# Two-layer transformer with windowed, distance-decay and linear attention and expert routing

A Trainium2 kernel in raw Bass, and a series of changes to it. Each change is traced through the code, then its result is given.

The kernel keeps the residual stream in `X` and each layer's update in `U`, both in SBUF, and runs a series of phases in which `pe`, `act`, `dve` and `pool` each execute their own program. `phase_end` drains an engine and makes it wait for the other three, so phases do not overlap. A `tr_*` phase normalises four chunks of 512 columns and transposes them for the attention, feed-forward or expert phase that follows. Inside a phase the engines hand tiles and the eight PSUM banks `B[0]` to `B[7]` to each other through counting semaphores whose thresholds grow with the chunk, batch or head index. In the linear-attention phase (`la_*`) the gate is formed as the reciprocal of one plus an exponential, with the exponent's input clamped at -80.

## The inputs

The reference program's inputs, by name, type and shape:

~~~text
L0_attn_x: float32 [8, 256, 128]
L0_attn_qkv_w: float32 [384, 128]
L0_attn_qkv_b: float32 [384]
L0_attn_out_w: float32 [128, 128]
L0_attn_out_b: float32 [128]
L0_attn_decay_alpha: float32 [16]
L0_ffn_wqkv: float32 [2, 128, 1536]
L0_ffn_q_scale: float32 [2, 64]
L0_ffn_k_scale: float32 [2, 64]
L0_ffn_wo: float32 [2, 512, 128]
L0_ffn_ln_g: float32 [2, 128]
L0_ffn_ln_b: float32 [2, 128]
L0_ffn_w1: float32 [2, 128, 682]
L0_ffn_b1: float32 [2, 682]
L0_ffn_w2: float32 [2, 341, 128]
L0_ffn_b2: float32 [2, 128]
L1_attn_w_qkv: float32 [128, 384]
L1_attn_b_qkv: float32 [384]
L1_attn_w_gate: float32 [128, 128]
L1_attn_b_gate: float32 [128]
L1_attn_w_proj: float32 [128, 128]
L1_attn_b_proj: float32 [128]
L1_attn_ln_g: float32 [128]
L1_attn_ln_b: float32 [128]
L1_ffn_Ws1: float32 [128, 512]
L1_ffn_bs1: float32 [512]
L1_ffn_Ws2: float32 [256, 128]
L1_ffn_bs2: float32 [128]
L1_ffn_We1: float32 [12, 128, 768]
L1_ffn_be1: float32 [12, 768]
L1_ffn_We2: float32 [12, 384, 128]
L1_ffn_be2: float32 [12, 128]
L1_ffn_Wr: float32 [128, 12]
L1_ffn_br: float32 [12]
~~~

## The kernel

This version passes the check below. Parts that the changes do not touch are left out, as marked.

~~~python
from contextlib import ExitStack
from types import SimpleNamespace
import concourse.bass as bass
import numpy as np
from concourse import mybir
F32 = mybir.dt.float32
U32 = mybir.dt.uint32
ALU = mybir.AluOpType
ACT = mybir.ActivationFunctionType
AX_X = mybir.AxisListType.X
P = 128
D = 128
NBATCH, SEQ = 8, 256
NT = NBATCH * SEQ // P
CH = 512
NCH = NT * P // CH
CT = CH // P
DEPTH, LH, LD, WIN = 2, 8, 64, 64
INNER = LH * LD
HID = int(D * 4 * 2 / 3)
HCH = [(0, 128), (128, 128), (256, HID - 256)]
QK_SCALE = 8.0
AH, AD = 16, 8
E, HS, HR, TAU = 12, 2 * D, 3 * D, 1.5
NEG = -1e25
LN_EPS, DEN_EPS = 1e-5, 1e-6
ARENA = 18432
V_BE1, V_BS1, V_B1, V_LG, V_LB, V_QKVB, V_LQKVB, V_LGATE, V_LNG, V_LNB, V_N = (
    0, 72, 76, 88, 90, 92, 95, 98, 99, 100, 101)
SEMS = """
ld_first ld_vec ld_rows ld_late ld_w1 ld_e0 ld_e1 vec_zero vec_ps vec_ready wt_ps wt_ready zeros_set tab_ready
ph_pe ph_act ph_dve ph_pool x_new stats_raw stats_ready rs_var rs_ready ln_done ln_ps ln_T u_copied
hT_ready q_ps k_ps v_ps sq_done rq_ab rk_ab qr_ready kadd_ready ss_raw ss_ready rn_ready rn_self kr_ready qT_ps qT_ready
kT_ps kT_ready v_ready sim_ready mx_ready smax_ready exp_done rden_ready probs_ready pT_ps pT_ready pv_done o_ready
y_ps x1_done
w1_free h_ps m_stats m_raw m_var m_rs hn_ready hnT_ps hT2_ready up_ps gelu_done act_ready dn_ps x1b_ready x2_ready xT_ps
xT_done x2_copied
ustg_ready aq_ps av_ps aq_ready av_ready a_qm a_sim a_mx a_max a_exp a_rd a_prob a_Tps a_Tready a_pv a_o a_yps a_out vm_ready
alpha_ready bias_ready
r_lps r_lsb r_ltps r_max r_idx r_m12 r_e r_w r_wps r_wT r_self s_up s_gelu s_act s_dn s_out e_up e_gelu e_act e_dn e_acc
n_xn n_proj n_min n_exp n_feat n_gexp n_g n_gd n_k n_v n_att n_am n_num n_den n_rec n_o n_oT_ps n_oT n_yps n_out n_fa
out_done fin_x vm_zero rs_self passed
""".split()
def rotary_tables():
    f = np.float32
    half = np.arange(0, LD, 2, dtype=f)
    inv = f(1.0) / np.power(f(10000.0), half / f(LD)).astype(f)
    t = np.arange(SEQ, dtype=f)
    fr = (t[:, None] * inv[None, :]).astype(f)
    fr = np.concatenate([fr, fr], -1)
    base = ((half + f(0.4 * LD)) / f(1.4 * LD)).astype(f)
    power = ((t - SEQ // 2) / f(WIN // 2)).astype(f)
    sc = np.power(base[None, :].astype(f), power[:, None]).astype(f)
    sc = np.concatenate([sc, sc], -1)
    sign = np.concatenate([-np.ones(LD // 2, f), np.ones(LD // 2, f)])
    cos, sin = np.cos(fr).astype(f), np.sin(fr).astype(f) * sign
    tabs = np.stack([cos * sc, sin * sc, cos / sc, sin / sc]).astype(f)
    return np.ascontiguousarray(tabs.reshape(4, 2, P, LD).transpose(2, 0, 1, 3))
# ... lines 59 to 77 left out
def build(nc, a, out, stages=99):
    with ExitStack() as ctx:
        def sb(name, shape, dt=F32):
            return ctx.enter_context(nc.sbuf_tensor(name, shape, dt))
        s = SimpleNamespace(**{n: ctx.enter_context(nc.semaphore(n)) for n in SEMS})
        B = [ctx.enter_context(nc.psum_tensor(f"bank{n}", [P, 512], F32)) for n in range(8)]
        X = sb("X", [P, NT, D])
        U = sb("U", [P, NT, D])
# ... lines 86 to 126 left out
        def cut(start, *shape):
            n = int(np.prod(shape))
            assert start + n <= ARENA
            v = arena[:, start:start + n]
            names = "abc"[:len(shape)]
            if len(shape) > 1:
                sizes = dict(zip(names[1:], shape[1:]))
                v = v.rearrange(f"p ({' '.join(names)}) -> p {' '.join(names)}", **sizes)
            return v
        st6 = sb("st6", [P, CT, 6])
        mv = sb("mv", [P, CT, 2])
        rs = sb("rs", [P, 5, CT])
        stg = sb("stg", [P, CT, D])
        stg_flat = stg[:, :, :].rearrange("p t d -> p (t d)")
        hT = sb("hT", [P, SEQ])
        kT = [cut(n * 2048, 4, 2, SEQ) for n in range(2)]
        qT = [cut(4096 + n * 1024, 4, SEQ) for n in range(2)]
        vv = [cut(6144 + n * 1024, 2, INNER) for n in range(2)]
        rab = cut(8192, 4, INNER)
        sq = cut(10240, 2 * INNER)
        qr = cut(11264, INNER)
# ... lines 148 to 169 left out
        VM_AT = 8192
# ... lines 171 to 187 left out
        xn = sb("xn", [P, CH])
        qf, kf, z0, z1, z2, noT = (cut(2304 + n * CH, CH) for n in range(6))
        vA = cut(5376, CT, D + 1)
        am = [cut(5892 + n * 384, 384) for n in range(2)]
        osb = cut(6660, CT, D)
        ndr = sb("ndr", [P, 2, CT])
        block = ctx.enter_context(nc.Block())
        engines = ("pe", "act", "dve", "pool")
        done = {"pe": s.ph_pe, "act": s.ph_act, "dve": s.ph_dve, "pool": s.ph_pool}
        def phase_end(eng, me, k):
            eng.drain().then_inc(done[me], 1)
            for other in engines:
                if other != me:
                    eng.wait_ge(done[other], k)
            eng.sem_inc(s.passed, 1)
        def wait_apart(eng, sem, count):
            eng.wait_ge(sem, count)
            eng.sem_inc(s.passed, 1)
        def bc(ap, shape):
            return ap.broadcast_to(shape)
        def heads(ap):
            return ap.rearrange("p (h d) -> p h d", h=LH)
        def flipped(ap):
            return ap.rearrange("p (h a d) -> p h a d", h=LH, a=2)[:, :, ::-1, :]
        N_FIRST, N_VEC, N_ROWS, N_LATE = 10, 21, 13, 14
        def setup_sync(sp):
            def row(ap, n):
                return ap.rearrange("(o n) -> o n", o=1).broadcast_to([P, n])
# ... lines 216 to 272 left out
        def setup_pool(pool):
# ... lines 274 to 277 left out
            for z in zeros:
                pool.memset(z, 0.0).then_inc(s.zeros_set, 1)
            pool.memset(mhalf[:, :], -0.5).then_inc(s.zeros_set, 1)
            pool.memset(ebase[:, :], float(np.e)).then_inc(s.zeros_set, 1)
            phase_end(pool, "pool", 1)
# ... lines 283 to 291 left out
        def setup_act(act):
            act.wait_ge(s.ld_rows, 16 * N_ROWS)
            act.wait_ge(s.alpha_ready, 1)
            act.activation(alpha_w[:, 1, :], alpha_w[:, 0, :], ACT.Exp).then_inc(s.alpha_ready, 1)
            act.wait_ge(s.alpha_ready, 2)
            act.activation(alpha_w[:, 2, :], alpha_w[:, 1, :], ACT.Ln, bias=1.0).then_inc(s.alpha_ready, 1)
            phase_end(act, "act", 1)
        def setup_dve(dve):
# ... lines 300 to 306 left out
                    dve.tensor_tensor(rtab[:, l, kind, :, :], rot[:, kind, :, :],
                                      bc(row_.unsqueeze(1), [P, 2, LD]), ALU.mult).then_inc(s.tab_ready, 1)
            dve.wait_ge(s.vec_ps, 1)
            dve.tensor_copy(vec[:, :], B[0][:, 0:V_N]).then_inc(s.vec_ready, 1)
            dve.wait_ge(s.wt_ps, 1)
            dve.tensor_copy(awT[:, :, :].rearrange("p c d -> p (c d)"), B[1][:, :]).then_inc(s.wt_ready, 1)
            dve.wait_ge(s.ld_late, 16 * N_LATE)
            dve.tensor_scalar(br_col[:, 1:2], br_col[:, 0:1], 1.0 / TAU, None, ALU.mult).then_inc(s.vec_ready, 1)
            dve.wait_ge(s.vec_ready, 2)
            dve.tensor_scalar(vec[:, V_QKVB:V_QKVB + 1], vec[:, V_QKVB:V_QKVB + 1], AD ** -0.5, None, ALU.mult)\
                .then_inc(s.vec_ready, 1)
            dve.wait_ge(s.alpha_ready, 3)
            dve.scalar_tensor_tensor(alpha[:, :], alpha[:, :], 0.0, alpha_w[:, 2, :], ALU.max, ALU.add)\
                .then_inc(s.alpha_ready, 1)
            phase_end(dve, "dve", 1)
        def tr_dve(dve, n, coef, ph):
            with dve.Fori(0, NCH) as c:
                k = c + n * NCH
                xc = X[:, bass.ts(c, CT), :]
# ... lines 326 to 335 left out
                m.then_inc(s.stats_ready, 1)
                dve.wait_ge(s.rs_ready, k + 1)
                for j in range(CT):
                    if j == 0:
                        pass
                    m = dve.tensor_scalar(stg[:, j, :], X[:, bass.ds(c * CT + j, 1), :].rearrange("p o d -> p (o d)"),
                                          mv[:, j, 0:1], rs[:, 1, j:j + 1], ALU.subtract, ALU.mult)
                m.then_inc(s.ln_done, 1)
                dve.wait_ge(s.ln_T, k + 1)
                dve.wait_ge(s.u_copied, k + 1)
            phase_end(dve, "dve", ph)
        def vm_zeros(pool):
            pool.memset(vm[:, :, :, :], 0.0).then_inc(s.vm_zero, 1)
        def kT_zeros(pool):
            for n in range(2):
                pool.memset(kT[n][:, :, :, :], 0.0).then_inc(s.zeros_set, 1)
        def vA_ones(pool):
            pool.memset(vA[:, :, D:D + 1], 1.0).then_inc(s.zeros_set, 1)
        def tr_pool(pool, n, ph, extra=None, twice=False):
            if extra:
                extra(pool)
            with pool.Fori(0, NCH) as c:
                k = c + n * NCH
                wait_apart(pool, s.stats_ready, k + 1)
                pool.tensor_scalar(rs[:, 0, :], mv[:, :, 1], LN_EPS, 0.0, ALU.add, ALU.add).then_inc(s.rs_var, 1)
                wait_apart(pool, s.rs_var, k + 1)
                if not twice:
                    pool.tensor_tensor(rs[:, 1, :], rs[:, 0, :], mhalf[:, 0:CT], ALU.pow).then_inc(s.rs_ready, 1)
                else:
                    pool.tensor_tensor(rs[:, 2, :], rs[:, 0, :], mhalf[:, 0:CT], ALU.pow).then_inc(s.rs_self, 1)
                    wait_apart(pool, s.rs_self, 5 * c + 1)
                    pool.tensor_tensor(rs[:, 3, :], rs[:, 2, :], rs[:, 2, :], ALU.mult).then_inc(s.rs_self, 1)
                    wait_apart(pool, s.rs_self, 5 * c + 2)
                    pool.tensor_tensor(rs[:, 4, :], rs[:, 3, :], mv[:, :, 1], ALU.mult).then_inc(s.rs_self, 1)
                    wait_apart(pool, s.rs_self, 5 * c + 3)
                    pool.tensor_scalar(rs[:, 3, :], rs[:, 4, :], LN_EPS, 0.0, ALU.add, ALU.add).then_inc(s.rs_self, 1)
                    wait_apart(pool, s.rs_self, 5 * c + 4)
                    pool.tensor_tensor(rs[:, 4, :], rs[:, 3, :], mhalf[:, 0:CT], ALU.pow).then_inc(s.rs_self, 1)
                    wait_apart(pool, s.rs_self, 5 * c + 5)
                    pool.tensor_tensor(rs[:, 1, :], rs[:, 2, :], rs[:, 4, :], ALU.mult).then_inc(s.rs_ready, 1)
            phase_end(pool, "pool", ph)
        def tr_pe(pe, n, ph):
            with pe.Fori(0, NCH) as c:
                k = c + n * NCH
                pe.wait_ge(s.ln_done, k + 1)
                for j in range(CT):
                    m = pe.transpose(B[0][:, j * P:(j + 1) * P], stg[:, j, :], ident[:, :])
                m.then_inc(s.ln_ps, 1)
                pe.wait_ge(s.ln_T, k + 1)
            phase_end(pe, "pe", ph)
# ... lines 386 to 394 left out
        BQ, BK, BV, BT, BS, BP, BO = B[0], B[1], B[2], B[3], (B[4], B[5]), B[6], B[7]
        def steps(eng, step):
            def flags(Q):
                return SimpleNamespace(att=0 <= Q < NT, prev=1 <= Q <= NT, prev2=Q >= 2, nx=0 <= Q + 1 < NT,
                                       rv=0 <= Q + 2 < NT, r1=Q + 2 >= 1, hv=Q % 2 == 1 and 0 <= Q + 3 < NT,
                                       first=Q + 1 <= 0, p2=lambda u, back: 4 * Q + u - back >= 0)
# ... lines 401 to 414 left out
        def geometry(q):
            t = q % 2
            return (q // 2) % 2, t, (P if t == 0 else 192), (0 if t == 0 else 64)
        def probs(q, par):
            return (pA if q % 2 == 0 else pB)[par]
        def lo_pe(pe, l, pb, ph):
            tb, qb, hb = pb * NT, pb * NT * 4, pb * NBATCH
            def sim(i, q, u, f):
                c, t, nk, k0 = geometry(q % 4)
                Q = 4 * i + q
                if u == 0:
                    pe.wait_ge(s.kT_ready, tb + Q + 1)
                if f.p2(u if q < 4 else 4 + u, 2):
                    pe.wait_ge(s.smax_ready, qb + 4 * Q + u - 1)
                pe.matmul(BS[u % 2][:, 0:2 * nk], qT[c][:, u, t * P:(t + 1) * P], kT[c][:, u, :, k0:k0 + nk],
                          start=True, stop=True).then_inc(s.sim_ready, 1)
            def turn(i, q, u, f):
                c, t, nk, k0 = geometry(q)
                n = qb + 4 * (4 * i + q) + u
                pe.wait_ge(s.probs_ready, n + 1)
                if f.p2(0, 0) and not (f.first_pair and u == 0):
                    pe.wait_ge(s.pT_ready, n)
                pr = probs(q, u % 2)
                for j in range(1 + t):
                    for x in range(2):
                        m = pe.transpose(BP[:, (2 * j + x) * P:(2 * j + x + 1) * P], pr[:, x, j * P:(j + 1) * P],
                                         ident[:, :])
                m.then_inc(s.pT_ps, 1)
            def pv(i, q, u, f):
                c, t, nk, k0 = geometry(q)
# ... lines 445 to 456 left out
            def step(i, q, f):
                Q = 4 * i + q
# ... lines 459 to 524 left out
        def wqkv_l(l, k):
            return wqkv[:, bass.ds(l, 1), k * INNER:(k + 1) * INNER].rearrange("p o n -> p (o n)")
        def wo_l(l, w):
            return wo[:, bass.ds(l, 1), w, :].rearrange("p o n -> p (o n)")
        def lo_dve(dve, l, pb, ph):
            tb, qb = pb * NT, pb * NT * 4
            hb = pb * NBATCH
            def table(kind, t):
                v = rtab[:, bass.ds(l, 1), kind, t, :]
                return v
            def step(i, q, f):
                c, t, nk, k0 = geometry(q)
                Q = 4 * i + q
                r = Q + 2
                tr_ = (q + 2) % 2
                for u in range(4):
# ... lines 541 to 570 left out
                    if u == 1 and f.rv:
# ... lines 572 to 576 left out
                        dve.wait_ge(s.ss_raw, tb + r + 1)
                        dve.tensor_scalar(ss[:, 1, :], ss[:, 0, :], 1e-24, None, ALU.max).then_inc(s.ss_ready, 1)
                    if f.rv and u in (1, 2, 3):
                        for kind in {1: (0,), 2: (1, 2), 3: (3,)}[u]:
# ... lines 581 to 588 left out
                            else:
                                tb_ = table(kind, tr_).rearrange("p o (a d) -> p o a d", a=2)
                                m = dve.tensor_tensor(rab[:, kind, :].rearrange("p (h a d) -> p h a d", h=LH, a=2),
                                                      flipped(bank[:, :]), bc(tb_, [P, LH, 2, LD // 2]), ALU.mult)
                                m.then_inc(s.rq_ab if kind == 1 else s.rk_ab, 1)
                    if u == 3 and f.hv:
                        if f.rv and not (f.first and not f.rv):
# ... lines 596 to 606 left out
        def lo_act(act, l, pb, ph):
            tb, qb = pb * NT, pb * NT * 4
            act.preload_act_table(ACT.Exp)
            def pt_evac(q, u, n):
                act.wait_ge(s.pT_ps, n)
                cols = 256 * (1 + q % 2)
                act.activation(pT[u % 2][:, 0:cols], BP[:, 0:cols], ACT.Copy).then_inc(s.pT_ready, 1)
            def step(i, q, f):
                c, t, nk, k0 = geometry(q)
                Q = 4 * i + q
# ... lines 617 to 663 left out
        def lo_pool(pool, l, pb, ph):
            tb, qb = pb * NT, pb * NT * 4
            def step(i, q, f):
                Q = 4 * i + q
                r = Q + 2
                rq = (q + 2) % 4
                if f.rv:
                    wait_apart(pool, s.ss_ready, tb + r + 1)
                    pool.tensor_tensor(rnp[:, :], ss[:, 1, :], mhalf[:, :], ALU.pow).then_inc(s.rn_self, 1)
                    wait_apart(pool, s.rn_self, tb + r + 1)
                    pool.tensor_scalar(rn[:, rq, 1, :], rnp[:, 0:8], QK_SCALE, 1.0, ALU.mult, ALU.mult)
# ... lines 675 to 687 left out
        MH, MT, MG, MY, MX = B[0], B[1], (B[2], B[3], B[4]), B[5], B[6]
        def over_batches(eng, head, body, tail):
            head(0)
            body(0, True, True)
            with eng.Fori(1, NBATCH - 1) as b:
                body(b, False, True)
            body(NBATCH - 1, False, False)
            tail(NBATCH)
        def ff_pe(pe, l, pb, ph):
            hb = pb * NBATCH
            def shifted(b):
# ... lines 699 to 704 left out
                pe.matmul(h3[:, :, 0:64], ident[:, :], ub[:, :, 0:64], start=True, stop=True)
                pe.matmul(h3[:, :, 64:128], shift[:, 0, :], ub[:, :, 64:128], start=True, stop=False,
                          skip_group_check=True)
                pe.matmul(h3[:, 1, 64:128], shift[:, 1, :], ub[:, 0, 64:128], start=False, stop=True,
                          skip_group_check=True).then_inc(s.h_ps, 1)
            def turned(b):
                pe.wait_ge(s.hn_ready, hb + b + 1)
                for t in range(2):
                    m = pe.transpose(MT[:, t * P:(t + 1) * P], hn[:, t * P:(t + 1) * P], ident[:, :])
                m.then_inc(s.hnT_ps, 1)
            def x_turned(b):
                pe.wait_ge(s.x2_ready, hb + b)
                if not (isinstance(b, int) and b == 1):
                    pe.wait_ge(s.xT_done, hb + b - 1)
                for t in range(2):
                    m = pe.transpose(MX[:, t * P:(t + 1) * P], xs[:, t * P:(t + 1) * P], ident[:, :])
                m.then_inc(s.xT_ps, 1)
            def head(b):
                shifted(b)
                turned(b)
            def body(b, is_first, more):
                if more:
                    shifted(b + 1)
# ... lines 728 to 749 left out
        def ff_dve(dve, l, pb, ph):
            hb = pb * NBATCH
            def stats(b):
                dve.wait_ge(s.h_ps, hb + b + 1)
                for t in range(2):
                    dve.bn_stats(st6[:, t, :], MH[:, t * P:(t + 1) * P]).then_inc(s.m_raw, 1)
                wait_apart(dve, s.m_raw, 2 * (hb + b) + 2)
                for t in range(2):
                    m = dve.bn_aggr(mv[:, t, :], st6[:, t, :])
                m.then_inc(s.m_stats, 1)
            def normed(b, is_first=False):
                dve.wait_ge(s.m_rs, hb + b + 1)
                if not is_first:
                    dve.wait_ge(s.hnT_ps, hb + b)
                for t in range(2):
                    m = dve.tensor_scalar(hn[:, t * P:(t + 1) * P], MH[:, t * P:(t + 1) * P], mv[:, t, 0:1],
                                          mrs[:, 1, t:t + 1], ALU.subtract, ALU.mult)
                m.then_inc(s.hn_ready, 1)
            def head(b):
                stats(b)
                normed(b, True)
# ... lines 771 to 791 left out
        def ff_act(act, l, pb, ph):
            hb = pb * NBATCH
            act.preload_act_table(ACT.Gelu)
            def head(b):
                wait_apart(act, s.hnT_ps, hb + b + 1)
                act.activation(hT2[:, :], MT[:, 0:SEQ], ACT.Identity, bias=vec[:, bass.ds(l + V_LB, 1)],
                               scale=vec[:, bass.ds(l + V_LG, 1)]).then_inc(s.hT2_ready, 1)
            def x_out(b):
                wait_apart(act, s.xT_ps, hb + b)
                act.activation(uT[:, bass.ts(b - 1, SEQ)], MX[:, 0:SEQ], ACT.Copy).then_inc(s.xT_done, 1)
            def body(b, is_first, more):
                for c, (h0, n) in enumerate(HCH):
                    wait_apart(act, s.up_ps, 3 * (hb + b) + c + 1)
                    act.activation(gl[0:n, c, 0:SEQ], MG[c][0:n, SEQ:2 * SEQ], ACT.Gelu,
                                   bias=vec[0:n, bass.ds(l * 6 + V_B1 + 3 + c, 1)]).then_inc(s.gelu_done, 1)
                if more:
                    head(b + 1)
                if not is_first:
                    x_out(b)
            over_batches(act, head, body, x_out)
            phase_end(act, "act", ph)
        def ff_pool(pool, l, pb, ph):
            hb = pb * NBATCH
            def head(b):
                wait_apart(pool, s.m_stats, hb + b + 1)
                pool.tensor_scalar(mrs[:, 0, :], mv[:, 0:2, 1], LN_EPS, 0.0, ALU.add, ALU.add).then_inc(s.m_var, 1)
                wait_apart(pool, s.m_var, hb + b + 1)
                pool.tensor_tensor(mrs[:, 1, :], mrs[:, 0, :], mhalf[:, 0:2], ALU.pow).then_inc(s.m_rs, 1)
            def body(b, is_first, more):
                if not is_first:
# ... lines 822 to 832 left out
        def ffn_sync(sp, site, ph0):
            with sp.Fori(0, DEPTH) as l:
                pb = l + site * DEPTH
                sp.wait_ge(s.ph_pe, ph0 + 2 * l)
                sp.dma_start(w1[:, :], a["L0_ffn_w1"][bass.ds(l, 1), :, :].rearrange("o k n -> (o k) n"))\
                    .then_inc(s.ld_w1, 16)
        def ffn(eng, name, site, ph0):
            parts = {"pe": (lo_pe, ff_pe), "act": (lo_act, ff_act), "dve": (lo_dve, ff_dve),
                     "pool": (lo_pool, ff_pool)}[name]
            with eng.Fori(0, DEPTH) as l:
                pb = l + site * DEPTH
                parts[0](eng, l, pb, ph0 + 1 + 2 * l)
                parts[1](eng, l, pb, ph0 + 2 + 2 * l)
# ... lines 846 to 858 left out
        def ap_act(act, ph):
            act.preload_act_table(ACT.Exp)
            with act.Fori(0, NCH) as c:
                act.wait_ge(s.aq_ps, c + 1)
                act.activation(qTa[:, bass.ts(c, CH)], B[0][:, :], ACT.Identity, bias=vec[:, V_QKVB:V_QKVB + 1],
                               scale=AD ** -0.5)
                act.activation(kTa[:, bass.ts(c, CH)], B[1][:, :], ACT.Identity,
                               bias=vec[:, V_QKVB + 1:V_QKVB + 2]).then_inc(s.aq_ready, 1)
            phase_end(act, "act", ph)
        def ap_dve(dve, ph):
# ... lines 869 to 878 left out
        AS, AP_, AO, AY = (B[4], B[5]), (B[6], B[3]), B[7], B[2]
        def over_sequences(eng, body, tail):
            body(0, True, False)
            with eng.Fori(1, NBATCH - 1) as b:
                body(b, False, False)
            body(NBATCH - 1, False, True)
            tail(NBATCH)
        def aa_pe(pe, ph):
            def sim(b, h):
# ... lines 888 to 894 left out
                m.then_inc(s.a_sim, 1)
            def turn(b, h):
                n = b * AH + h
                pe.wait_ge(s.a_prob, n + 1)
                if not (isinstance(n, int) and n < 2):
                    pe.wait_ge(s.a_Tready, n - 1)
                for j in range(2):
                    for t in range(2):
                        m = pe.transpose(AP_[h % 2][:, (2 * j + t) * P:(2 * j + t + 1) * P],
                                         pA[h % 2][:, t, j * P:(j + 1) * P], ident[:, :])
                m.then_inc(s.a_Tps, 1)
# ... lines 906 to 916 left out
            def out_proj(b):
                pe.wait_ge(s.a_o, b)
                if not (isinstance(b, int) and b == 1):
                    pe.wait_ge(s.a_out, b - 1)
                for t in range(2):
                    m = pe.matmul(AY[:, t * P:(t + 1) * P], oTa[:, t * P:(t + 1) * P], awT[:, 3, :],
                                  start=True, stop=True)
                m.then_inc(s.a_yps, 1)
# ... lines 925 to 940 left out
            def tail(b):
                turn(b - 1, AH - 1)
                pv(b - 1, AH - 2)
                pv(b - 1, AH - 1)
                out_proj(b)
# ... lines 946 to 948 left out
        def aa_dve(dve, ph):
            def masked(b, h):
                dve.tensor_scalar(qm[h % 2][:, :], qTa[:, bass.ts(b, SEQ)], headmask[:, h:h + 1], None, ALU.mult)\
                    .then_inc(s.a_qm, 1)
            def scaled(n, par):
                dve.wait_ge(s.a_exp, n)
                dve.reciprocal(rden[:, par, :], den[:, par, :]).then_inc(s.a_rd, 1)
                dve.wait_ge(s.a_rd, n)
                for t in range(2):
                    m = dve.tensor_scalar(pA[par][:, t, :], pA[par][:, t, :], rden[:, par, t:t + 1], None, ALU.mult)
                m.then_inc(s.a_prob, 1)
            def result(b):
                dve.wait_ge(s.a_yps, b)
                dve.tensor_tensor(U[:, bass.ts(b - 1, 2), :], AY[:, 0:SEQ].rearrange("p (t d) -> p t d", t=2),
                                  bc(ob_row[:, :].unsqueeze(1), [P, 2, D]), ALU.add).then_inc(s.a_out, 1)
            def body(b, is_first, is_last):
                for h in range(AH):
# ... lines 966 to 973 left out
                    dve.wait_ge(s.a_mx, n + 1)
                    dve.tensor_scalar(nb[:, par, :], mx[:, par, :], -1.0, None, ALU.mult).then_inc(s.a_max, 1)
                    if h + 2 < AH:
                        masked(b, h + 2)
# ... lines 978 to 983 left out
            def tail(b):
                scaled(AH * b, 1)
                result(b)
# ... lines 987 to 992 left out
            def evac(n, par, back_ok):
                act.wait_ge(s.a_Tps, n)
                if back_ok:
                    act.wait_ge(s.a_pv, n - 2)
                act.activation(pT[par][:, :], AP_[par][:, :], ACT.Copy).then_inc(s.a_Tready, 1)
            def outs(b):
                act.wait_ge(s.a_pv, AH * b)
                if not (isinstance(b, int) and b == 1):
                    act.wait_ge(s.a_yps, b - 1)
                act.activation(oTa[:, :], AO[:, 0:SEQ], ACT.Copy).then_inc(s.a_o, 1)
# ... lines 1003 to 1015 left out
            def tail(b):
                evac(AH * b, 1, True)
                outs(b)
            over_sequences(act, body, tail)
            phase_end(act, "act", ph)
        def aa_pool(pool, ph):
            pool.wait_ge(s.vm_zero, 1)
            with pool.Fori(0, NBATCH) as b:
                wait_apart(pool, s.a_pv, AH * b)
# ... lines 1025 to 1031 left out
        def mr_pe(pe, k0, ph):
            with pe.Fori(0, NCH) as c:
                k = c + k0 * NCH
                uc = uT[:, bass.ts(c, CH)]
                pe.matmul(B[0][0:E, :], wr[:, :], uc, start=True, stop=True).then_inc(s.r_lps, 1)
                for g in range(2):
                    for half in range(2):
                        m = pe.matmul(B[1 + 2 * g + half][:, :], ws1[:, (2 * half + g) * P:(2 * half + g + 1) * P], uc,
                                      start=True, stop=True)
                    m.then_inc(s.s_up, 1)
                wait_apart(pe, s.r_lsb, k + 1)
                for j in range(CT):
                    m = pe.transpose(B[0][:, j * E:(j + 1) * E], lgT[:, j * P:(j + 1) * P], ident[0:E, 0:E])
                m.then_inc(s.r_ltps, 1)
                pe.wait_ge(s.r_w, 3 * k + 3)
                for j in range(CT):
                    m = pe.transpose(B[6][0:E, j * P:(j + 1) * P], wst[:, j, :], ident[:, :])
                m.then_inc(s.r_wps, 1)
                pe.wait_ge(s.r_wT, k + 1)
                pe.wait_ge(s.s_act, 2 * k + 2)
                for j in range(CT):
                    js = slice(j * P, (j + 1) * P)
                    pe.matmul(B[5][:, js], act_b[:, 0, js], ws2[:, 0, :], start=True, stop=False)
                    pe.matmul(B[5][:, js], act_b[:, 1, js], ws2[:, 1, :], start=False, stop=False)
                    m = pe.matmul(B[5][:, js], wT[:, js], be2[:, :], start=False, stop=True)
                m.then_inc(s.s_dn, 1)
                pe.wait_ge(s.s_out, k + 1)
            phase_end(pe, "pe", ph)
        def mr_act(act, k0, ph):
            act.preload_act_table(ACT.Gelu)
            with act.Fori(0, NCH) as c:
                k = c + k0 * NCH
                wait_apart(act, s.r_lps, k + 1)
                act.activation(lgT[:, :], B[0][0:E, :], ACT.Identity, bias=br_col[:, 1:2], scale=1.0 / TAU)\
                    .then_inc(s.r_lsb, 1)
                for g in range(2):
                    wait_apart(act, s.s_up, 2 * k + g + 1)
                    act.activation(gl[:, g, :], B[2 + 2 * g][:, :], ACT.Gelu, bias=vec[:, V_BS1 + 2 + g:V_BS1 + 3 + g])\
                        .then_inc(s.s_gelu, 1)
                wait_apart(act, s.r_wps, k + 1)
                act.activation(wT[:, :], B[6][0:E, :], ACT.Copy).then_inc(s.r_wT, 1)
            phase_end(act, "act", ph)
        def mr_dve(dve, k0, ph):
            with dve.Fori(0, NCH) as c:
                k = c + k0 * NCH
                dve.wait_ge(s.r_ltps, k + 1)
                dve.tensor_copy(lg[:, :, :].rearrange("p t e -> p (t e)"), B[0][:, 0:CT * E]).then_inc(s.r_max, 1)
                wait_apart(dve, s.r_max, 2 * k + 1)
                for j in range(CT):
                    m = dve.max(top[:, j, :], lg[:, j, :])
                m.then_inc(s.r_max, 1)
                wait_apart(dve, s.r_max, 2 * k + 2)
                for j in range(CT):
                    m = dve.max_index(idx[:, j, :], top[:, j, :], lg[:, j, :])
                m.then_inc(s.r_idx, 1)
                dve.tensor_tensor(rw[:, :, 0], top[:, :, 1], top[:, :, 0], ALU.subtract).then_inc(s.r_m12, 1)
                for g in range(2):
                    dve.wait_ge(s.s_gelu, 2 * k + g + 1)
                    dve.scalar_tensor_tensor(act_b[:, g, :], B[1 + 2 * g][:, :], vec[:, V_BS1 + g:V_BS1 + g + 1],
                                             gl[:, g, :], ALU.add, ALU.mult).then_inc(s.s_act, 1)
                wait_apart(dve, s.r_idx, k + 1)
                dve.tensor_copy(idf[:, :, :], idx[:, :, 0:2]).then_inc(s.r_self, 1)
                dve.wait_ge(s.r_e, k + 1)
                dve.tensor_scalar(rw[:, :, 0], rw[:, :, 1], 1.0, None, ALU.add).then_inc(s.r_self, 1)
                dve.wait_ge(s.r_self, 5 * k + 2)
                dve.reciprocal(rw[:, :, 2], rw[:, :, 0]).then_inc(s.r_self, 1)
                dve.wait_ge(s.r_self, 5 * k + 3)
                dve.tensor_tensor(rw[:, :, 3], rw[:, :, 1], rw[:, :, 2], ALU.mult).then_inc(s.r_self, 1)
                dve.wait_ge(s.r_self, 5 * k + 4)
                for j in range(CT):
                    dve.tensor_scalar(wtmp[:, j, :], iota[:, :], idf[:, j, 0:1], rw[:, j, 2:3], ALU.is_equal, ALU.mult)
                    m = dve.tensor_scalar(wst[:, j, :], iota[:, :], idf[:, j, 1:2], rw[:, j, 3:4], ALU.is_equal, ALU.mult)
                m.then_inc(s.r_w, 1)
                dve.wait_ge(s.r_w, 3 * k + 1)
                dve.tensor_tensor(wst[:, :, :], wst[:, :, :], wtmp[:, :, :], ALU.add).then_inc(s.r_w, 1)
                dve.wait_ge(s.r_w, 3 * k + 2)
                dve.tensor_copy(wts[:, bass.ts(c, CT), :], wst[:, :, :]).then_inc(s.r_w, 1)
                dve.wait_ge(s.s_dn, k + 1)
                dve.tensor_tensor(U[:, bass.ts(c, CT), :], B[5][:, :].rearrange("p (t d) -> p t d", t=CT),
                                  bc(bs2_row[:, :].unsqueeze(1), [P, CT, D]), ALU.add).then_inc(s.s_out, 1)
                dve.sem_inc(s.r_self, 1)
            phase_end(dve, "dve", ph)
        def mr_pool(pool, k0, ph):
            with pool.Fori(0, NCH) as c:
                k = c + k0 * NCH
                wait_apart(pool, s.r_m12, k + 1)
                pool.tensor_tensor(rw[:, :, 1], ebase[:, :], rw[:, :, 0], ALU.pow).then_inc(s.r_e, 1)
            phase_end(pool, "pool", ph)
        def me_pe(pe, k0, ph):
            base = k0 * E * NCH
            def up(e, sl, c, i, wait):
                if wait:
                    pe.wait_ge(s.e_act, (base + e * NCH + c) * 3 - 2 + i)
                for half in range(2):
                    m = pe.matmul(B[2 * i + half][:, :], we1[sl][:, (3 * half + i) * P:(3 * half + i + 1) * P],
                                  uT[:, bass.ts(c, CH)], start=True, stop=True)
                m.then_inc(s.e_up, 1)
# ... lines 1129 to 1137 left out
            def first(e, sl):
                for i in range(3):
                    up(e, sl, 0, i, False)
            def rest(e, sl, c):
                up(e, sl, c, 0, True)
                down(e, sl, c - 1)
                up(e, sl, c, 1, True)
                up(e, sl, c, 2, True)
# ... lines 1146 to 1168 left out
            def acts(e, n):
                for i in range(3):
                    dve.wait_ge(s.e_gelu, n * 3 + i + 1)
                    if i == 0:
                        dve.wait_ge(s.e_dn, n)
                    dve.scalar_tensor_tensor(act_b[:, i, :], B[2 * i][:, :], vec[:, bass.ds(e * 6 + i, 1)], gl[:, i, :],
                                             ALU.add, ALU.mult).then_inc(s.e_act, 1)
            def add(e, c):
                dve.wait_ge(s.e_dn, base + e * NCH + c + 1)
                for j in range(CT):
                    ut = U[:, bass.ds(c * CT + j, 1), :].rearrange("p o d -> p (o d)")
                    m = dve.scalar_tensor_tensor(ut, B[6][:, j * P:(j + 1) * P],
                                                 wflat[:, bass.ds((c * CT + j) * E + e, 1)], ut, ALU.mult, ALU.add)
                m.then_inc(s.e_acc, 1)
# ... lines 1183 to 1191 left out
            def load(ep, sl):
                ld = (s.ld_e0, s.ld_e1)[sl]
                e = ep * 2 + sl
                sp.dma_start(we1[sl][:, :], a["L1_ffn_We1"][bass.ds(e, 1), :, :].rearrange("o k n -> (o k) n"))\
                    .then_inc(ld, 16)
                sp.dma_start(we2[sl][:, :, :], a["L1_ffn_We2"][bass.ds(e, 1), :, :]
                             .rearrange("o (c k) n -> k (o c) n", k=P)).then_inc(ld, 16)
# ... lines 1199 to 1205 left out
        def la_pe(pe, ph):
            with pe.Fori(0, NCH) as c:
                pe.wait_ge(s.n_xn, c + 1)
                for k, w in ((0, nqkv[:, 0:D]), (1, nqkv[:, D:2 * D]), (2, ngate[:, :])):
                    pe.matmul(B[k][:, :], w, xn[:, :], start=True, stop=True).then_inc(s.n_proj, 1)
                for j in range(CT):
                    m = pe.matmul(B[3][:, j * P:(j + 1) * P], xn[:, j * P:(j + 1) * P], nqkv[:, 2 * D:3 * D],
                                  start=True, stop=True)
                m.then_inc(s.n_proj, 1)
                pe.wait_ge(s.n_feat, 2 * c + 2)
                for b in range(2):
# ... lines 1217 to 1238 left out
                pe.wait_ge(s.n_out, c + 1)
            phase_end(pe, "pe", ph)
        def la_act(act, ph):
            act.preload_act_table(ACT.Exp)
            with act.Fori(0, NCH) as c:
                if True:
                    wait_apart(act, s.n_out, c)
                act.activation(xn[:, :], uT[:, bass.ts(c, CH)], ACT.Identity, bias=vec[:, V_LNB:V_LNB + 1],
                               scale=vec[:, V_LNG:V_LNG + 1]).then_inc(s.n_xn, 1)
                wait_apart(act, s.n_g, c + 1)
                act.activation(z2[:, :], z2[:, :], ACT.Exp, scale=-1.0).then_inc(s.n_gexp, 1)
                for k in range(2):
                    wait_apart(act, s.n_min, 2 * c + k + 1)
                    z = (z0, z1)[k]
                    act.activation(z[:, :], z[:, :], ACT.Exp).then_inc(s.n_exp, 1)
                wait_apart(act, s.n_oT_ps, c + 1)
                act.activation(noT[:, :], B[4][:, :], ACT.Copy).then_inc(s.n_oT, 1)
            phase_end(act, "act", ph)
        def la_dve(dve, ph):
            bq, bk = (vec[:, V_LQKVB + k:V_LQKVB + k + 1] for k in range(2))
            with dve.Fori(0, NCH) as c:
                dve.wait_ge(s.n_proj, 4 * c + 1)
                dve.tensor_scalar(z0[:, :], B[0][:, :], bq, 0.0, ALU.add, ALU.min).then_inc(s.n_min, 1)
                dve.tensor_scalar(qf[:, :], B[0][:, :], bq, 0.0, ALU.add, ALU.max).then_inc(s.n_gd, 1)
                dve.wait_ge(s.n_proj, 4 * c + 3)
                dve.tensor_scalar(z2[:, :], B[2][:, :], vec[:, V_LGATE:V_LGATE + 1], -80.0, ALU.add, ALU.max)\
                    .then_inc(s.n_g, 1)
                dve.wait_ge(s.n_gexp, c + 1)
                dve.tensor_scalar(z2[:, :], z2[:, :], 1.0, None, ALU.add).then_inc(s.n_gd, 1)
                dve.wait_ge(s.n_gd, 4 * c + 2)
                dve.reciprocal(z2[:, :], z2[:, :]).then_inc(s.n_gd, 1)
                dve.wait_ge(s.n_gd, 4 * c + 3)
                dve.scalar_tensor_tensor(kf[:, :], B[1][:, :], bk, z2[:, :], ALU.add, ALU.mult).then_inc(s.n_gd, 1)
                dve.wait_ge(s.n_gd, 4 * c + 4)
                dve.tensor_scalar(z1[:, :], kf[:, :], 0.0, None, ALU.min).then_inc(s.n_min, 1)
                dve.wait_ge(s.n_exp, 2 * c + 1)
                dve.tensor_tensor(qf[:, :], qf[:, :], z0[:, :], ALU.add).then_inc(s.n_feat, 1)
                dve.wait_ge(s.n_exp, 2 * c + 2)
                dve.scalar_tensor_tensor(kf[:, :], kf[:, :], 0.0, z1[:, :], ALU.max, ALU.add).then_inc(s.n_feat, 1)
                dve.wait_ge(s.n_proj, 4 * c + 4)
                dve.tensor_tensor(vA[:, :, 0:D], B[3][:, :].rearrange("p (t d) -> p t d", t=CT),
                                  bc(lbv_row[:, :].unsqueeze(1), [P, CT, D]), ALU.add).then_inc(s.n_v, 1)
# ... lines 1281 to 1283 left out
                for b in range(2):
                    dve.wait_ge(s.n_num, 2 * c + b + 1)
                    dve.tensor_scalar(ndr[:, 0, 2 * b:2 * b + 2],
                                      B[6 + b][:, 0:2 * (D + 1)].rearrange("p (t d) -> p t d", t=2)[:, :, D],
                                      DEN_EPS, None, ALU.add).then_inc(s.n_den, 1)
                dve.wait_ge(s.n_den, 2 * c + 2)
                dve.reciprocal(ndr[:, 1, :], ndr[:, 0, :]).then_inc(s.n_rec, 1)
# ... lines 1291 to 1299 left out
        def fin_dve(dve, coef):
            with dve.Fori(0, NCH) as c:
                xc = X[:, bass.ts(c, CT), :]
                dve.scalar_tensor_tensor(xc, U[:, bass.ts(c, CT), :], coef, xc, ALU.mult, ALU.add).then_inc(s.fin_x, 1)
        def fin_sync(sp):
            per_seq = out.rearrange("b (t p) d -> p (b t) d", p=P)
            for c in range(NCH):
                sp.wait_ge(s.fin_x, c + 1)
                sp.dma_start(per_seq[:, c * CT:(c + 1) * CT, :], X[:, c * CT:(c + 1) * CT, :]).then_inc(s.out_done, 16)
            sp.wait_ge(s.out_done, 16 * NCH)
        def nothing(eng, me, ph):
            phase_end(eng, me, ph)
        COEF = [0.0, 0.5, 1.0, 0.5, 0.5, 1.0, 0.5]
# ... lines 1313 to 1398 left out
        def _(pool):
# ... lines 1400 to 1407 left out
                aa_pool(pool, 9)
            if stages >= 3:
                tr_pool(pool, 2, 10, kT_zeros)
                ffn(pool, "pool", 1, 10)
            if stages >= 4:
                tr_pool(pool, 3, 15)
                mr_pool(pool, 0, 16)
                nothing(pool, "pool", 17)
            if stages >= 5:
                tr_pool(pool, 4, 18, vA_ones, twice=True)
                nothing(pool, "pool", 19)
            if stages >= 6:
                tr_pool(pool, 5, 20)
                mr_pool(pool, 1, 21)
                nothing(pool, "pool", 22)
_INS = ["L0_attn_x", "L0_attn_qkv_w", "L0_attn_qkv_b", "L0_attn_out_w", "L0_attn_out_b", "L0_attn_decay_alpha",
        "L0_ffn_wqkv", "L0_ffn_q_scale", "L0_ffn_k_scale", "L0_ffn_wo", "L0_ffn_ln_g", "L0_ffn_ln_b", "L0_ffn_w1",
        "L0_ffn_b1", "L0_ffn_w2", "L0_ffn_b2", "L1_attn_w_qkv", "L1_attn_b_qkv", "L1_attn_w_gate", "L1_attn_b_gate",
        "L1_attn_w_proj", "L1_attn_b_proj", "L1_attn_ln_g", "L1_attn_ln_b", "L1_ffn_Ws1", "L1_ffn_bs1", "L1_ffn_Ws2",
        "L1_ffn_bs2", "L1_ffn_We1", "L1_ffn_be1", "L1_ffn_We2", "L1_ffn_be2", "L1_ffn_Wr", "L1_ffn_br"]
def kernel(**inputs):
# ... lines 1429 to 1436 left out
    for name, value in arrays.items():
        aps[name[3:]] = nc.dram_tensor(name, value.shape, mybir.dt.from_np(value.dtype), kind="ExternalInput").ap()
    out = nc.dram_tensor("out_0", (NBATCH, SEQ, D), F32, kind="ExternalOutput").ap()
# ... lines 1440 to 1443 left out
~~~

## The check

Each version is built for the chip and then run in the instruction-level simulator with its race detector on. The run must end, and the outputs must be finite and agree with the reference within bounds. A version can fail by a data race (a PSUM bank conflict among them), a semaphore race, a deadlock, NaN or inf, wrong values, a read of memory that it has not written, or a refusal by the build. The simulator fills memory that was never written with NaN and refuses most reads of bytes that still belong to an earlier tile.

## Change 1, to the kernel above

~~~diff
--- before.py
+++ after.py
@@ -39,7 +39,7 @@
 alpha_ready bias_ready
 r_lps r_lsb r_ltps r_max r_idx r_m12 r_e r_w r_wps r_wT r_self s_up s_gelu s_act s_dn s_out e_up e_gelu e_act e_dn e_acc
 n_xn n_proj n_min n_exp n_feat n_gexp n_g n_gd n_k n_v n_att n_am n_num n_den n_rec n_o n_oT_ps n_oT n_yps n_out n_fa
-out_done fin_x vm_zero rs_self passed
+out_done fin_x vm_zero passed
 """.split()
 def rotary_tables():
     f = np.float32
@@ -135,7 +135,7 @@
             return v
         st6 = sb("st6", [P, CT, 6])
         mv = sb("mv", [P, CT, 2])
-        rs = sb("rs", [P, 5, CT])
+        rs = sb("rs", [P, 2, CT])
         stg = sb("stg", [P, CT, D])
         stg_flat = stg[:, :, :].rearrange("p t d -> p (t d)")
         hT = sb("hT", [P, SEQ])
@@ -313,6 +313,8 @@
             dve.wait_ge(s.ld_late, 16 * N_LATE)
             dve.tensor_scalar(br_col[:, 1:2], br_col[:, 0:1], 1.0 / TAU, None, ALU.mult).then_inc(s.vec_ready, 1)
             dve.wait_ge(s.vec_ready, 2)
+            dve.tensor_scalar(vec[:, V_LGATE:V_LGATE + 1], vec[:, V_LGATE:V_LGATE + 1], -1.0, None, ALU.mult)\
+                .then_inc(s.vec_ready, 1)
             dve.tensor_scalar(vec[:, V_QKVB:V_QKVB + 1], vec[:, V_QKVB:V_QKVB + 1], AD ** -0.5, None, ALU.mult)\
                 .then_inc(s.vec_ready, 1)
             dve.wait_ge(s.alpha_ready, 3)
@@ -351,7 +353,7 @@
                 pool.memset(kT[n][:, :, :, :], 0.0).then_inc(s.zeros_set, 1)
         def vA_ones(pool):
             pool.memset(vA[:, :, D:D + 1], 1.0).then_inc(s.zeros_set, 1)
-        def tr_pool(pool, n, ph, extra=None, twice=False):
+        def tr_pool(pool, n, ph, extra=None):
             if extra:
                 extra(pool)
             with pool.Fori(0, NCH) as c:
@@ -359,20 +361,7 @@
                 wait_apart(pool, s.stats_ready, k + 1)
                 pool.tensor_scalar(rs[:, 0, :], mv[:, :, 1], LN_EPS, 0.0, ALU.add, ALU.add).then_inc(s.rs_var, 1)
                 wait_apart(pool, s.rs_var, k + 1)
-                if not twice:
-                    pool.tensor_tensor(rs[:, 1, :], rs[:, 0, :], mhalf[:, 0:CT], ALU.pow).then_inc(s.rs_ready, 1)
-                else:
-                    pool.tensor_tensor(rs[:, 2, :], rs[:, 0, :], mhalf[:, 0:CT], ALU.pow).then_inc(s.rs_self, 1)
-                    wait_apart(pool, s.rs_self, 5 * c + 1)
-                    pool.tensor_tensor(rs[:, 3, :], rs[:, 2, :], rs[:, 2, :], ALU.mult).then_inc(s.rs_self, 1)
-                    wait_apart(pool, s.rs_self, 5 * c + 2)
-                    pool.tensor_tensor(rs[:, 4, :], rs[:, 3, :], mv[:, :, 1], ALU.mult).then_inc(s.rs_self, 1)
-                    wait_apart(pool, s.rs_self, 5 * c + 3)
-                    pool.tensor_scalar(rs[:, 3, :], rs[:, 4, :], LN_EPS, 0.0, ALU.add, ALU.add).then_inc(s.rs_self, 1)
-                    wait_apart(pool, s.rs_self, 5 * c + 4)
-                    pool.tensor_tensor(rs[:, 4, :], rs[:, 3, :], mhalf[:, 0:CT], ALU.pow).then_inc(s.rs_self, 1)
-                    wait_apart(pool, s.rs_self, 5 * c + 5)
-                    pool.tensor_tensor(rs[:, 1, :], rs[:, 2, :], rs[:, 4, :], ALU.mult).then_inc(s.rs_ready, 1)
+                pool.tensor_tensor(rs[:, 1, :], rs[:, 0, :], mhalf[:, 0:CT], ALU.pow).then_inc(s.rs_ready, 1)
             phase_end(pool, "pool", ph)
         def tr_pe(pe, n, ph):
             with pe.Fori(0, NCH) as c:
@@ -1245,8 +1234,9 @@
                     wait_apart(act, s.n_out, c)
                 act.activation(xn[:, :], uT[:, bass.ts(c, CH)], ACT.Identity, bias=vec[:, V_LNB:V_LNB + 1],
                                scale=vec[:, V_LNG:V_LNG + 1]).then_inc(s.n_xn, 1)
-                wait_apart(act, s.n_g, c + 1)
-                act.activation(z2[:, :], z2[:, :], ACT.Exp, scale=-1.0).then_inc(s.n_gexp, 1)
+                wait_apart(act, s.n_proj, 4 * c + 3)
+                act.activation(z2[:, :], B[2][:, :], ACT.Exp, bias=vec[:, V_LGATE:V_LGATE + 1], scale=-1.0)\
+                    .then_inc(s.n_gexp, 1)
                 for k in range(2):
                     wait_apart(act, s.n_min, 2 * c + k + 1)
                     z = (z0, z1)[k]
@@ -1260,9 +1250,6 @@
                 dve.wait_ge(s.n_proj, 4 * c + 1)
                 dve.tensor_scalar(z0[:, :], B[0][:, :], bq, 0.0, ALU.add, ALU.min).then_inc(s.n_min, 1)
                 dve.tensor_scalar(qf[:, :], B[0][:, :], bq, 0.0, ALU.add, ALU.max).then_inc(s.n_gd, 1)
-                dve.wait_ge(s.n_proj, 4 * c + 3)
-                dve.tensor_scalar(z2[:, :], B[2][:, :], vec[:, V_LGATE:V_LGATE + 1], -80.0, ALU.add, ALU.max)\
-                    .then_inc(s.n_g, 1)
                 dve.wait_ge(s.n_gexp, c + 1)
                 dve.tensor_scalar(z2[:, :], z2[:, :], 1.0, None, ALU.add).then_inc(s.n_gd, 1)
                 dve.wait_ge(s.n_gd, 4 * c + 2)
@@ -1414,7 +1401,7 @@
                 mr_pool(pool, 0, 16)
                 nothing(pool, "pool", 17)
             if stages >= 5:
-                tr_pool(pool, 4, 18, vA_ones, twice=True)
+                tr_pool(pool, 4, 18, vA_ones)
                 nothing(pool, "pool", 19)
             if stages >= 6:
                 tr_pool(pool, 5, 20)
~~~

The change gives every `tr_pool` site one inverse square root, drops `rs_self` and three rows of `rs`, negates the `V_LGATE` column in `setup_dve`, and lets `la_act` form `z2` straight from `B[2]` without the clamp. Two things are to be checked: whether a single normalisation meets the reference at the former `twice=True` site, and whether `z2` holds the finite exponential of the negated biased gate.

With v for `mv[:, :, 1]`, the kept lines give r = (v + 1e-5)^-0.5 in `rs[:, 1, :]`. The deleted branch gave r times (r²v + 1e-5)^-0.5, and r²v is v/(v + 1e-5), so its extra factor is about 1 + 5e-6(1/v - 1): 1.000045 at v = 0.1. The single normalisation agrees with the reference, and two rows of `rs` hold all it writes.

For `z2`, `la_pe` sums D = 128 products of `xn` and `ngate` into `B[2]` and raises `n_proj` to 4c + 3, which `la_act` awaits. The ScalarE page of the Trainium skill gives func(scale * in + bias), so with `scale=-1.0` and the negated column the argument is -(gate + bias): order and sign are right.

The deleted `ALU.max` with -80.0 held that argument at 80, and e^80 is 5.5e34. Now no line bounds it, while fp32 ends at e^88.7. Gate sums below -88.7 make the `Exp` from `B[2]` infinite. Arithmetically the later reciprocal would return zero, so the rule broken is the check's finiteness.

Verdict: it produces NaN or inf.

Result: the version produced NaN or inf.

~~~text
NonfiniteError: dt.float32@bank2_set:[[512, 128], [1, 512]]_acted has 10866 nonfinite elements, 16.5802001953125%
~~~

## Change 2, to the kernel above

~~~diff
--- before.py
+++ after.py
@@ -359,20 +359,7 @@
                 wait_apart(pool, s.stats_ready, k + 1)
                 pool.tensor_scalar(rs[:, 0, :], mv[:, :, 1], LN_EPS, 0.0, ALU.add, ALU.add).then_inc(s.rs_var, 1)
                 wait_apart(pool, s.rs_var, k + 1)
-                if not twice:
-                    pool.tensor_tensor(rs[:, 1, :], rs[:, 0, :], mhalf[:, 0:CT], ALU.pow).then_inc(s.rs_ready, 1)
-                else:
-                    pool.tensor_tensor(rs[:, 2, :], rs[:, 0, :], mhalf[:, 0:CT], ALU.pow).then_inc(s.rs_self, 1)
-                    wait_apart(pool, s.rs_self, 5 * c + 1)
-                    pool.tensor_tensor(rs[:, 3, :], rs[:, 2, :], rs[:, 2, :], ALU.mult).then_inc(s.rs_self, 1)
-                    wait_apart(pool, s.rs_self, 5 * c + 2)
-                    pool.tensor_tensor(rs[:, 4, :], rs[:, 3, :], mv[:, :, 1], ALU.mult).then_inc(s.rs_self, 1)
-                    wait_apart(pool, s.rs_self, 5 * c + 3)
-                    pool.tensor_scalar(rs[:, 3, :], rs[:, 4, :], LN_EPS, 0.0, ALU.add, ALU.add).then_inc(s.rs_self, 1)
-                    wait_apart(pool, s.rs_self, 5 * c + 4)
-                    pool.tensor_tensor(rs[:, 4, :], rs[:, 3, :], mhalf[:, 0:CT], ALU.pow).then_inc(s.rs_self, 1)
-                    wait_apart(pool, s.rs_self, 5 * c + 5)
-                    pool.tensor_tensor(rs[:, 1, :], rs[:, 2, :], rs[:, 4, :], ALU.mult).then_inc(s.rs_ready, 1)
+                pool.tensor_tensor(rs[:, 1, :], rs[:, 0, :], mhalf[:, 0:CT], ALU.pow).then_inc(s.rs_ready, 1)
             phase_end(pool, "pool", ph)
         def tr_pe(pe, n, ph):
             with pe.Fori(0, NCH) as c:
~~~

The change removes the `twice` branch from the body of `tr_pool`, so every call writes `rs[:, 1, :]` with one `ALU.pow`, while the `twice` parameter and `rs_self` stay declared. Two things are to be checked: whether the outputs stay within bounds when the `twice=True` site normalises once, and whether `rs_ready` rises once per chunk, after `rs[:, 0, :]` is complete, with nothing waiting on `rs_self`.

Call `mv[:, :, 1]` v. The remaining lines compute (v + 1e-5)^-0.5. The deleted branch multiplied that r by (r²v + 1e-5)^-0.5, where r²v = v/(v + 1e-5) is 1 minus about 1e-5/v. The extra factor is therefore near 1 + 5e-6(1/v - 1): nothing to first order at v = 1, 5e-4 at v = 0.01. A row already centred by `mv[:, j, 0:1]` has mean zero, so a second normalisation subtracts nothing more. From v = 0.5 up the factor stays within 5e-6 of 1, a shift that bounds on the outputs can absorb.

Per chunk `pool` waits for `stats_ready` at k + 1, writes `rs[:, 0, :]` with an increment of `rs_var`, waits for `rs_var` at k + 1, and only then runs the `ALU.pow` that raises `rs_ready` by one. At site 4, k runs from 16 to 19, and `tr_dve` waits for k + 1 before it reads `rs[:, 1, j:j + 1]`. The waits on `rs_self`, at 5 * c + 1 to 5 * c + 5, left together with their five increments; rows 2 to 4 of `rs` were that branch's scratch.

Verdict: it passes the check.

Result: the version passed the check.

## Change 3, on top of change 2

~~~diff
--- before.py
+++ after.py
@@ -39,7 +39,7 @@
 alpha_ready bias_ready
 r_lps r_lsb r_ltps r_max r_idx r_m12 r_e r_w r_wps r_wT r_self s_up s_gelu s_act s_dn s_out e_up e_gelu e_act e_dn e_acc
 n_xn n_proj n_min n_exp n_feat n_gexp n_g n_gd n_k n_v n_att n_am n_num n_den n_rec n_o n_oT_ps n_oT n_yps n_out n_fa
-out_done fin_x vm_zero rs_self passed
+out_done fin_x vm_zero
 """.split()
 def rotary_tables():
     f = np.float32
@@ -135,7 +135,7 @@
             return v
         st6 = sb("st6", [P, CT, 6])
         mv = sb("mv", [P, CT, 2])
-        rs = sb("rs", [P, 5, CT])
+        rs = sb("rs", [P, 2, CT])
         stg = sb("stg", [P, CT, D])
         stg_flat = stg[:, :, :].rearrange("p t d -> p (t d)")
         hT = sb("hT", [P, SEQ])
@@ -196,13 +196,13 @@
         done = {"pe": s.ph_pe, "act": s.ph_act, "dve": s.ph_dve, "pool": s.ph_pool}
         def phase_end(eng, me, k):
             eng.drain().then_inc(done[me], 1)
+            eng.wait_ge(done[me], 1)
             for other in engines:
                 if other != me:
                     eng.wait_ge(done[other], k)
-            eng.sem_inc(s.passed, 1)
         def wait_apart(eng, sem, count):
+            eng.wait_ge(sem, 1)
             eng.wait_ge(sem, count)
-            eng.sem_inc(s.passed, 1)
         def bc(ap, shape):
             return ap.broadcast_to(shape)
         def heads(ap):
@@ -313,6 +313,8 @@
             dve.wait_ge(s.ld_late, 16 * N_LATE)
             dve.tensor_scalar(br_col[:, 1:2], br_col[:, 0:1], 1.0 / TAU, None, ALU.mult).then_inc(s.vec_ready, 1)
             dve.wait_ge(s.vec_ready, 2)
+            dve.tensor_scalar(vec[:, V_LGATE:V_LGATE + 1], vec[:, V_LGATE:V_LGATE + 1], -1.0, None, ALU.mult)\
+                .then_inc(s.vec_ready, 1)
             dve.tensor_scalar(vec[:, V_QKVB:V_QKVB + 1], vec[:, V_QKVB:V_QKVB + 1], AD ** -0.5, None, ALU.mult)\
                 .then_inc(s.vec_ready, 1)
             dve.wait_ge(s.alpha_ready, 3)
@@ -351,7 +353,7 @@
                 pool.memset(kT[n][:, :, :, :], 0.0).then_inc(s.zeros_set, 1)
         def vA_ones(pool):
             pool.memset(vA[:, :, D:D + 1], 1.0).then_inc(s.zeros_set, 1)
-        def tr_pool(pool, n, ph, extra=None, twice=False):
+        def tr_pool(pool, n, ph, extra=None):
             if extra:
                 extra(pool)
             with pool.Fori(0, NCH) as c:
@@ -701,8 +703,6 @@
                 m.then_inc(s.hnT_ps, 1)
             def x_turned(b):
                 pe.wait_ge(s.x2_ready, hb + b)
-                if not (isinstance(b, int) and b == 1):
-                    pe.wait_ge(s.xT_done, hb + b - 1)
                 for t in range(2):
                     m = pe.transpose(MX[:, t * P:(t + 1) * P], xs[:, t * P:(t + 1) * P], ident[:, :])
                 m.then_inc(s.xT_ps, 1)
@@ -1232,8 +1232,9 @@
                     wait_apart(act, s.n_out, c)
                 act.activation(xn[:, :], uT[:, bass.ts(c, CH)], ACT.Identity, bias=vec[:, V_LNB:V_LNB + 1],
                                scale=vec[:, V_LNG:V_LNG + 1]).then_inc(s.n_xn, 1)
-                wait_apart(act, s.n_g, c + 1)
-                act.activation(z2[:, :], z2[:, :], ACT.Exp, scale=-1.0).then_inc(s.n_gexp, 1)
+                wait_apart(act, s.n_proj, 4 * c + 3)
+                act.activation(z2[:, :], B[2][:, :], ACT.Exp, bias=vec[:, V_LGATE:V_LGATE + 1], scale=-1.0)\
+                    .then_inc(s.n_gexp, 1)
                 for k in range(2):
                     wait_apart(act, s.n_min, 2 * c + k + 1)
                     z = (z0, z1)[k]
@@ -1247,9 +1248,6 @@
                 dve.wait_ge(s.n_proj, 4 * c + 1)
                 dve.tensor_scalar(z0[:, :], B[0][:, :], bq, 0.0, ALU.add, ALU.min).then_inc(s.n_min, 1)
                 dve.tensor_scalar(qf[:, :], B[0][:, :], bq, 0.0, ALU.add, ALU.max).then_inc(s.n_gd, 1)
-                dve.wait_ge(s.n_proj, 4 * c + 3)
-                dve.tensor_scalar(z2[:, :], B[2][:, :], vec[:, V_LGATE:V_LGATE + 1], -80.0, ALU.add, ALU.max)\
-                    .then_inc(s.n_g, 1)
                 dve.wait_ge(s.n_gexp, c + 1)
                 dve.tensor_scalar(z2[:, :], z2[:, :], 1.0, None, ALU.add).then_inc(s.n_gd, 1)
                 dve.wait_ge(s.n_gd, 4 * c + 2)
@@ -1401,7 +1399,7 @@
                 mr_pool(pool, 0, 16)
                 nothing(pool, "pool", 17)
             if stages >= 5:
-                tr_pool(pool, 4, 18, vA_ones, twice=True)
+                tr_pool(pool, 4, 18, vA_ones)
                 nothing(pool, "pool", 19)
             if stages >= 6:
                 tr_pool(pool, 5, 20)
~~~

The change replaces `passed` increments with additional waits for 1 in `phase_end` and `wait_apart`, removes the `xT_done` wait from `x_turned`, shrinks `rs`, and forms `z2` from `B[2]` with a negated `V_LGATE`. Two things are to be checked: whether every semaphore given to `wait_apart`, such as `n_out`, can reach 1 before its first wait, and whether `x_out` finishes reading `MX` before `x_turned` rewrites it.

`la_act` calls `wait_apart(act, s.n_out, c)`, which at c = 0 now demands `n_out` at 1 before `n_xn` is first raised, while `la_pe` begins its projections with `pe.wait_ge(s.n_xn, c + 1)`. That stall, and the unclamped `Exp` behind it, belong to phase 19. The feed-forward code of site 0 comes earlier: `ffn(pool, "pool", 1, 10)` is site 1, in phases 11 to 14, and phases 15 to 22 hold no `ffn` call, so site 0 runs before `aa_pool` in phase 9, which has a zero count of its own on `a_pv`. The fault in site 0 is met first.

There `MX` is `B[6]`. In `ff_act` each `body(b)` with b from 1 to 6 runs three Gelus, `head(b + 1)`, then `x_out(b)`, which reads `MX[:, 0:SEQ]` and raises `xT_done`. With hb = 0, `x_turned(7)` now waits only for `x2_ready` at 7, a count for `xs`. The signals `gelu_done` and `hT2_ready` raised in `body(6)` come from activations ahead of `x_out(6)`.

The deleted wait, `xT_done` at 6, was the edge from that read to the next write. PE's transposes can enter bank 6 while Activation reads it on the same 128 partitions. The PSUM page of the Trainium skill says such accesses collide in hardware with an error.

Verdict: it fails with a data race.

Result: the version failed with a data race.

~~~text
PsumBankConflict: PSUM bank conflict (core 0): PE WRITE(bank6) and the earlier Activation READ(bank6) both use PSUM bank 6, partitions 0-31, and nothing orders them: the earlier instruction is Activation instruction #349 and engine PE is only synchronized with Activation instructions through #348. Two engines may not access one 2048-byte PSUM bank within the same 32-partition quadrant at the same time, reads included and whether or not their bytes overlap (here partitions 0-127 on Activation and 0-127 on PE): the bank is one single-ported RAM per partition and the hardware does not arbitrate. On trn2 the NEFF runs to completion and NRT reports TRAINIUM_NC_ERROR_TYPE_PSUM_COLLISION (NRT_EXEC_COMPLETED_WITH_ERR, code 1004), a colliding read can return corrupted data and a colliding Activation or DVE write is mostly dropped; measured for every pairing of a PE write, an Activation read or write and a DVE read or write in one block, clean across quadrants and across banks. Order the two with a semaphore wait, or put them on different banks. (neuron-cc's scheduler fences such pairs, in a pass concourse does not run; Tile serializes the accesses to each PSUM bank.)
[cut]
~~~
